# A change to a kernel

A Trainium2 kernel in raw Bass. Each change is traced through the code before it is run; then its result is given, and at the end why.

## The inputs

From the reference program:

~~~python
kernel_name = 'mk_decoder_preln_d1_seqx_r4_3f988f'
~~~

The reference program's inputs, by name, type and shape:

~~~text
x: float32 [4, 512, 512]
ctx_1024: float32 [4, 512, 256]
L0_attn_Wq: float32 [512, 512]
L0_attn_Wk: float32 [512, 512]
L0_attn_Wv: float32 [512, 512]
L0_attn_Wo: float32 [512, 512]
L0_xattn_Wq: float32 [128, 256]
L0_xattn_bq: float32 [128]
L0_xattn_Wk: float32 [128, 256]
L0_xattn_bk: float32 [128]
L0_ffn_gate_W_packed: int32 [4096, 256]
L0_ffn_gate_scales: float32 [4096, 16]
L0_ffn_up_W_packed: int32 [4096, 256]
L0_ffn_up_scales: float32 [4096, 16]
L0_ffn_down_W_packed: int32 [512, 2048]
L0_ffn_down_scales: float32 [512, 128]
~~~

## The kernel

This version passes the check below. Parts that the changes do not touch are left out, as marked.

~~~python
from contextlib import ExitStack
import numpy as np
import concourse.bass as bass
from concourse import mybir
F32 = mybir.dt.float32
F16 = mybir.dt.float16
I32 = mybir.dt.int32
U32 = mybir.dt.uint32
I16 = mybir.dt.int16
U8 = mybir.dt.uint8
ALU = mybir.AluOpType
ACT = mybir.ActivationFunctionType
AX = mybir.AxisListType
RMAX = bass.bass_isa.ReduceOp.max
P = 128
B, T, D = 4, 512, 512
HEADS, DH = 16, 32
C, DX = 256, 128
F = 4096
QBLOCK = 32
TT = T // P
KT = D // P
HG = HEADS // 4
UNITS = HG * TT
NB = F // 256
HALF = 768
EPS = 1e-5
XS = 2.0 ** 11
QS = 2.0 ** -18
AS = 2.0 ** 14
TOP = 127 + 12
CAP = 127 + 60
LUT = 2.0 ** 14
NEG = -3.0e38
WEIGHTS = ("q", "k", "v", "o")
SG, SU, SD = 4, 5, 6
class Steps:
    def __init__(self, eng, sem, base, per):
        self.eng, self.sem, self.base, self.per, self.k = eng, sem, base, per, 0
    def mark(self, ins):
        ins.then_inc(self.sem, 1)
        self.k += 1
    def settle(self):
        self.eng.wait_ge(self.sem, self.base + self.k)
    def end(self):
        assert self.k == self.per, (self.k, self.per)
def decoder_layer(nc, x, ctx_1024, Wq, Wk, Wv, Wo, xWq, xbq, xWk, xbk, gate_p, gate_s, up_p, up_s, down_p, down_s, out):
    with ExitStack() as ctx:
        def sem(name):
            return ctx.enter_context(nc.semaphore(name))
        def psum(name, shape, dt):
            return ctx.enter_context(nc.psum_tensor(name, shape, dt))
        def keep(name, shape, dt):
            return ctx.enter_context(nc.sbuf_tensor(name, shape, dt))
        packed_t = nc.dram_tensor("packed_t", (2 * NB, P, HALF), I16, kind="Internal").ap()
        scale_t = nc.dram_tensor("scale_t", (2 * NB, 8, HALF), F32, kind="Internal").ap()
        qk_dram = nc.dram_tensor("qk_dram", (2, 2, D, T), F16, kind="Internal").ap()
        xf_dram = nc.dram_tensor("xf_dram", (B, P, 2 * KT * T), F16, kind="Internal").ap()
        bank = [psum(f"bank{i}", [P, 512], F32) for i in range(8)]
        X = keep("X", [P, B * TT, D], F32)
        fac = keep("fac", [P, 7], F32)
        ifac = keep("ifac", [P, 7], F32)
        col = keep("col", [P, 12], F32)
        C_EXP, C_NEXP, C_O, C_G, C_I, C_OUT, C_SG, C_SU, C_SD = (col[:, i:i + 1] for i in range(9))
        tmpc = keep("tmpc", [P, 4], F32)
        first = ExitStack()
        def sb(name, shape, dt):
            return first.enter_context(nc.sbuf_tensor(name, shape, dt))
        w_split = sb("w_split", [P, 4, 2, KT, D], F16)
        prob = sb("prob", [P, 2, 4, T], F32)
        qk = sb("qk", [P, 4, 2, T], F16)
        xt = sb("xt", [P, 2, KT, T], F16)
        c_in = sb("c_in", [P, TT, C], F32)
        stack = sb("stack", [P, 2, HEADS, T], F16)
        prob_t = sb("prob_t", [P, 2, 4, T], F32)
        V = sb("V", [P, TT, D], F32)
        v_beyond = sb("v_beyond", [P, TT - 1, D], F32)
        w_raw = stack[:].rearrange("p a h t -> p (a h t)").bitcast(F32).rearrange("p (w k n) -> p w k n", w=4, k=KT)
        xn = sb("xn", [P, TT, D], F32)
        o_t = sb("o_t", [P, 2, HG, T], F16)
        att_t = sb("att_t", [P, 2, KT, T], F16)
        c_t = prob_t[:, 0, 0:2, :]
        qk_x = prob_t[:, 1, 0:2, :]
        e_p = prob[:, 1, :, :]
        xw_t = sb("xw_t", [P, 2, 2, DX], F32)
        xb = sb("xb", [P, 2], F32)
        o_sum = sb("o_sum", [P, T], F32)
        den = sb("den", [P, 2, 4], F32)
        den_all = sb("den_all", [P, 2, 4], F32)
        r_col = sb("r_col", [P, 2, 4], F32)
        r_den = sb("r_den", [P, 2, P], F32)
        e_zero = sb("e_zero", [P, 2, 4], F32)
        v_zero = sb("v_zero", [P, 2, P], F32)
        mask = sb("mask", [P, T], F32)
        ident = sb("ident", [P, P], F32)
        ident16 = sb("ident16", [P, P], F16)
        ones = V[:].rearrange("p t d -> p (t d)")[:, 0:T]
        o_raw = o_t[:].rearrange("p a h t -> p (a h t)").bitcast(F32)
        gs_in = o_raw[:, 0:1024].rearrange("p (i n k) -> p i n k", i=2, k=D // QBLOCK)
        ds_in = o_raw[:, 1024:1536].rearrange("p (t k) -> p t k", t=KT)
        gu_st = [X[0:16, 2 * TT:4 * TT].rearrange("p t d -> p (t d)"),
                 prob_t[0:16].rearrange("p a j t -> p (a j t)")]
        d_st = v_beyond[:, 0]
        xw = v_beyond[:, 1].rearrange("p (i c) -> p i c", i=2)
        most = sb("most", [P, 7], F32)
        most_all = sb("most_all", [P, 7], F32)
        expo = sb("expo", [P, 2, 7], I32)
        pk_in = sb("pk_in", [P, 6, C], I32)
        pk_16 = sb("pk_16", [P, 6, C], F16)
        pk_t = sb("pk_t", [P, 2, HALF], I16)
        st6 = sb("st6", [P, TT, 6], F32)
        mv = sb("mv", [P, TT, 2], F32)
        var = sb("var", [P, TT], F32)
        rs = sb("rs", [P, 2, TT], F32)
        rsi = sb("rsi", [P, TT], I32)
        mx = sb("mx", [P, 2, 4], F32)
        nmx = sb("nmx", [P, 2, 4], F32)
        x_nm = sb("x_nm", [P, 4], F32)
        x_den = sb("x_den", [P, 4], F32)
        x_rden = sb("x_rden", [P, 4], F32)
        first.close()
        second = ExitStack()
        def sb2(name, shape, dt):
            return second.enter_context(nc.sbuf_tensor(name, shape, dt))
        ring = sb2("ring", [P, 8, 2, 2, HALF], F16)
        pk_in2 = sb2("pk_in2", [P, 2, HALF], I16)
        sc_in = sb2("sc_in", [P, 2, HALF], F32)
        bits = sb2("bits", [P, HALF // 2], U32)
        codes = sb2("codes", [P, 2, HALF // 2], U32)
        w_full = sb2("w_full", [P, 2, HALF], F32)
        xf = sb2("xf", [P, 2, 2, KT, T], F16)
        g_sb = sb2("g_sb", [P, 2, T], F32)
        sq = sb2("sq", [P, 2, T], F32)
        cube = sb2("cube", [P, 2, T], F32)
        th = sb2("th", [P, 2, T], F32)
        gel = sb2("gel", [P, 2, T], F32)
        inter = sb2("inter", [P, 2, T], F32)
        hid = sb2("hid", [P, 2, 2, T], F16)
        second.close()
        ld_w = [sem(f"ld_w{w}") for w in range(4)]
        ld_s, ld_x0, ld_x, ld_small = (sem(n) for n in ("ld_s", "ld_x0", "ld_x", "ld_small"))
        ld_ctx, ld_pk = sem("ld_ctx"), sem("ld_pk")
        const_ones, const_done = sem("const_ones"), sem("const_done")
        most_done, all_done, fac_step = sem("most_done"), sem("all_done"), sem("fac_step")
        w_hi, w_lo = sem("w_hi"), sem("w_lo")
        st_full, st_out, st_scaled, st_stored, sd_stored = (sem(n) for n in ("st_full", "st_out", "st_scaled", "st_stored", "sd_stored"))
        xw_full, xw_done = sem("xw_full"), sem("xw_done")
        ln_step = [sem(f"ln{i}_step") for i in range(3)]
        ln_done = [sem(f"ln{i}_done") for i in range(3)]
        spread_full = [sem(f"spread{i}_full") for i in range(3)]
        spread_hi = [sem(f"spread{i}_hi") for i in range(3)]
        spread_lo = [sem(f"spread{i}_lo") for i in range(3)]
        qkv_full, qk_hi, qk_lo, v_out = (sem(n) for n in ("qkv_full", "qk_hi", "qk_lo", "v_out"))
        vb_full, vb_out, e_zero_done, v_zero_done = (sem(n) for n in ("vb_full", "vb_out", "e_zero_done", "v_zero_done"))
        stacked = [sem(f"stacked{i}") for i in range(4)]
        s_full, max_done, shift_done, exp_done = (sem(n) for n in ("s_full", "max_done", "shift_done", "exp_done"))
        qk_in, t_full = [sem(f"qk_in{i}") for i in range(4)], sem("t_full")
        pt_act, pt_dve, av_done, o_done, o_hi, o_lo = (sem(n) for n in ("pt_act", "pt_dve", "av_done", "o_done", "o_hi", "o_lo"))
        den_done, rcol_done, r_full, rden_out = (sem(n) for n in ("den_done", "rcol_done", "r_full", "rden_out"))
        wo_full, x1_done, mix_full, x2_done = (sem(n) for n in ("wo_full", "x1_done", "mix_full", "x2_done"))
        ct_full, ct_done, qkx_full, qkx_done = (sem(n) for n in ("ct_full", "ct_done", "qkx_full", "qkx_done"))
        en_full, en_max, en_exp, en_step, att_full, att_hi, att_lo = (
            sem(n) for n in ("en_full", "en_max", "en_exp", "en_step", "att_full", "att_hi", "att_lo"))
        pk_conv, pk_full, pk_out0, pk_out1, pk_stored = (sem(n) for n in ("pk_conv", "pk_full", "pk_out0", "pk_out1", "pk_stored"))
        xf_stored = sem("xf_stored")
        in_pk, in_xf = [sem("in_pk0"), sem("in_pk1")], [sem("in_xf0"), sem("in_xf1")]
        dq_step, dq_full, dq_hi, dq_lo = (sem(n) for n in ("dq_step", "dq_full", "dq_hi", "dq_lo"))
        g_full, u_full, g_out, sq_out, cube_out, th_out = (sem(n) for n in ("g_full", "u_full", "g_out", "sq_out", "cube_out", "th_out"))
        gel_out, int_out, hid_hi, hid_lo, down_done, acc_full, acc_out = (
            sem(n) for n in ("gel_out", "int_out", "hid_hi", "hid_lo", "down_done", "acc_full", "acc_out"))
        out_stored, passed = sem("out_stored"), sem("passed")
        LN_PARTS = 2 * TT + 3 + 9 + TT
        ROWS = 4 * UNITS
        wide = [(i + 1) * P for i in range(TT)]
        def turn_slot(h):
            return h + 2 * (max(0, h - 2) // 16) + max(0, h // 4 - 1)
        def pack_slot(r, half):
            return (turn_slot(16 * r + 17) + 1 if r < HG - 1 else recip_slot(UNITS - 2) + 1) + half
        def recip_slot(u):
            return turn_slot(4 * u + 7) + 1 if u < UNITS - 1 else pack_slot(HG - 1, 1) + 1
        def turn_bank(slot):
            return bank[(4, 5, 7)[slot % 3]]
        def turn_read(n, slot):
            for u in range(UNITS):
                if slot == recip_slot(u):
                    return rden_out, n * UNITS + u + 1
                for j in range(4):
                    if slot == turn_slot(4 * u + j):
                        return (pt_act, n * 3 * UNITS + 3 * u + j + 1) if j < 3 else (pt_dve, n * UNITS + u + 1)
            r, half = next((r, half) for r in range(HG) for half in range(2) if slot == pack_slot(r, half))
            return (pk_out0, pk_out1)[half], n * (NB // B) + r + 1
        AHEAD = 3
        AT_RECIP, AT_DIVIDE, AT_OUT = 9, 12, 0
        AT_SUMS, AT_TURNED, AT_RECIPROCALS = 1, 3, 2
        def beyond_units(n, u):
            return n * HG * (TT - 1) + u // TT * (TT - 1) + min(u % TT + 1, TT - 1)
        def alone(eng, sem, value):
            eng.wait_ge(sem, value)
            eng.sem_inc(passed, 1)
        def walk(body):
            def run(eng):
                with eng.Fori(0, B - 1) as n:
                    body(n, False)
                body(B - 1, True)
            return run
        block = ctx.enter_context(nc.Block())
        @block.sync
        def _(sp):
            sp.sem_inc(xf_stored, 16)
            sp.dma_start(X[:, 0:TT, :], x[0].rearrange("(t p) d -> p t d", p=P)).then_inc(ld_x0, 16)
            for i, src in enumerate((gate_s, up_s)):
                sp.dma_start(gs_in[:, i].rearrange("p (n r) k -> p n (r k)", r=2),
                             src.rearrange("(n p r) k -> p n (r k)", p=P, r=2)).then_inc(ld_s, 16)
            sp.dma_start(ds_in[:], down_s.rearrange("(t p) k -> p t k", p=P)).then_inc(ld_s, 16)
            for w, src in enumerate((Wq, Wk, Wv, Wo)):
                sp.dma_start(w_raw[:, w], src.rearrange("(k p) n -> p k n", p=P)).then_inc(ld_w[w], 16)
            for i, (w, bv) in enumerate(((xWq, xbq), (xWk, xbk))):
                sp.dma_start(xw[:, i], w).then_inc(ld_small, 16)
                sp.dma_start(xb[:, i:i + 1], bv.rearrange("(p a) -> p a", a=1)).then_inc(ld_small, 16)
            def load_x(b):
                sp.dma_start(X[:, b * TT:(b + 1) * TT, :], x[b].rearrange("(t p) d -> p t d", p=P)).then_inc(ld_x, 16)
            def load_ctx(n):
                if not isinstance(n, int) or n > 0:
                    sp.wait_ge(ct_full, n * 2)
                sp.dma_start(c_in[:], ctx_1024[n].rearrange("(t p) c -> p t c", p=P) if isinstance(n, int)
                             else ctx_1024[bass.ds(n, 1)].rearrange("a (t p) c -> p (a t) c", p=P)).then_inc(ld_ctx, 16)
            def stack_heads(n, groups):
                def fetch(g):
                    c, which = g // 2, g % 2
                    sp.wait_ge(qk_in[g % 4], n * 32 + 16 * (g // 4) + 16)
                    for part in range(4):
                        hl = part % 2 if which == 0 else part // 2
                        sp.dma_start(stack[32 * part:32 * part + 32, which, 4 * c:4 * c + 4, :],
                                     qk_dram[which, hl, P * c:P * c + P, :].rearrange("(j d) t -> d j t", d=DH)).then_inc(stacked[g % 4], 16)
                for g in groups:
                    c, which = g // 2, g % 2
                    sp.wait_ge(qk_lo, n * 2 * HG + g + 1)
                    sp.dma_start(qk_dram[which, :, P * c:P * c + P, :].rearrange("a p t -> p a t"), qk[:, g % 4]).then_inc(qk_in[g % 4], 16)
                    if g > groups[0]:
                        fetch(g - 1)
                fetch(groups[-1])
            load_ctx(0)
            load_x(1)
            def store_scales(i):
                sp.wait_ge(st_scaled, i + 1)
                for kk in range(2):
                    hb, piece = (0, kk) if i == 0 else (kk, 2 * (1 - kk))
                    dst = scale_t.rearrange("(n a) k c -> k n a c", a=2)[:, :, hb, 256 * piece:256 * piece + 256]
                    sp.dma_start(dst, gu_st[i][8 * kk:8 * kk + 8, :].rearrange("k (n c) -> k n c", n=NB)).then_inc(st_stored, 16)
            sp.wait_ge(w_lo, 4)
            stack_heads(0, (0, 1, 2, 3))
            store_scales(0)
            store_scales(1)
            stack_heads(0, (4, 5, 6, 7))
            sp.wait_ge(st_stored, 16 * 4)
            for b in range(2, B):
                load_x(b)
            sp.wait_ge(st_scaled, 3)
            for nb in range(NB):
                sp.dma_start(scale_t[2 * nb + 1, :, 256:768], d_st[8 * nb:8 * nb + 8, :]).then_inc(sd_stored, 16)
            def load_half(hb, slot, ready):
                sp.dma_start(pk_in2[:, slot], packed_t[bass.ds(hb, 1)].rearrange("a p c -> p (a c)")).then_inc(in_pk[ready], 16)
                rows = scale_t[bass.ds(hb, 1)]
                sp.dma_start(sc_in[:, slot], bass.AP(rows.tensor, rows.offset, [[HALF, 8], [0, 16], [1, HALF]])).then_inc(in_pk[ready], 16)
            def load_xf(b, slot, ready):
                sp.dma_start(xf[:, slot].rearrange("p a k t -> p (a k t)"),
                             xf_dram[bass.ds(b, 1)].rearrange("a p c -> p (a c)")).then_inc(in_xf[ready], 16)
            def store_xf(n):
                sp.wait_ge(spread_lo[2], (n + 1) * KT)
                sp.dma_start(xf_dram[bass.ds(n, 1)].rearrange("a p c -> p (a c)"),
                             o_t[:].rearrange("p a k t -> p (a k t)")).then_inc(xf_stored, 16)
            def load_packed(nb):
                for i, src in enumerate((gate_p, up_p)):
                    rows = src.rearrange("(n p r) w -> n p r w", p=P, r=2)
                    sp.dma_start(pk_in[:, 2 * i:2 * i + 2, :], rows[bass.ds(nb, 1)].rearrange("a p r w -> p (a r) w")).then_inc(ld_pk, 16)
                cols = down_p.rearrange("(t p) (n w) -> n p t w", p=P, w=P)
                sp.dma_start(pk_in[:, 4:6, :].rearrange("p a (b w) -> p (a b) w", w=P),
                             cols[bass.ds(nb, 1)].rearrange("a p t w -> p (a t) w")).then_inc(ld_pk, 16)
            def body(n, last):
                first_nb = n * (NB // B)
                load_packed(first_nb)
                if not last:
                    load_ctx(n + 1)
                else:
                    sp.wait_ge(sd_stored, 16 * NB)
                    sp.wait_ge(v_out, B * TT)
                    load_half(0, 0, 0)
                    load_half(1, 1, 1)
                for r in range(NB // B):
                    nb = first_nb + r
                    if r + 1 < NB // B:
                        sp.wait_ge(pk_conv, 6 * nb + 6)
                        load_packed(nb + 1)
                    sp.wait_ge(pk_out0, nb + 1)
                    sp.dma_start(packed_t[bass.ds(2 * nb, 1)].rearrange("a p c -> p (a c)"), pk_t[:, 0]).then_inc(pk_stored, 16)
                    sp.wait_ge(pk_out1, nb + 1)
                    sp.dma_start(packed_t[bass.ds(2 * nb + 1, 1)].rearrange("a p c -> p (a c)"), pk_t[:, 1]).then_inc(pk_stored, 16)
                    if last and r == 1:
                        sp.wait_ge(dq_full, 1)
                        load_half(2, 0, 0)
                sp.wait_ge(pk_stored, 32 * (first_nb + NB // B))
                if not last:
                    stack_heads(n + 1, range(2 * HG))
                else:
                    sp.wait_ge(s_full, B * ROWS)
                    load_xf(0, 0, 0)
                    sp.wait_ge(dq_full, 2)
                    load_half(3, 1, 1)
                if not last:
                    store_xf(n)
            walk(body)(sp)
            def mlp_loads(i2, odd, dequant, nxt):
                it = 2 * i2 + odd
                if dequant:
                    sp.wait_ge(dq_full, it + 3)
                    load_half(it + 4, odd, odd)
                if nxt:
                    if not isinstance(it, int) or it > 0:
                        sp.wait_ge(down_done, 4 * it - 1 + 1)
                    load_xf((it + 1) % B, 1 - odd, 1 - odd)
            def store(it):
                sp.wait_ge(acc_out, it + 1)
                sp.dma_start(out[it % B].rearrange("(t p) d -> p t d", p=P), X[:, (it % B) * TT:(it % B + 1) * TT, :]).then_inc(out_stored, 16)
            mlp_loads(0, 0, True, True)
            store_xf(B - 1)
            sp.wait_ge(xf_stored, 16 * B + 16)
            mlp_loads(0, 1, True, True)
            with sp.Fori(1, 14) as i2:
                mlp_loads(i2, 0, True, True)
                mlp_loads(i2, 1, True, True)
            for it in range(28, 32):
                mlp_loads(it // 2, it % 2, False, it < 31)
                if it > 28:
                    store(it - 1)
            store(31)
            sp.wait_ge(out_stored, 16 * B)
        @block.gpsimd
        def _(pool):
            nc.gpsimd.memset(ones[:], 1.0).then_inc(const_ones, 1)
            pool.wait_ge(const_ones, 1)
            nc.gpsimd.affine_select(out=mask[:], in_=ones[:], compare_op=ALU.is_ge, fill=0.0, base=3 * P,
                                    pattern=[[-1, T]], channel_multiplier=1).then_inc(const_done, 1)
            nc.gpsimd.affine_select(out=ident[:], in_=ones[:, 0:P], compare_op=ALU.is_equal, fill=0.0, base=0,
                                    pattern=[[-1, P]], channel_multiplier=1).then_inc(const_done, 1)
            nc.gpsimd.affine_select(out=ident16[:], in_=ones[:, 0:P], compare_op=ALU.is_equal, fill=0.0, base=0,
                                    pattern=[[-1, P]], channel_multiplier=1).then_inc(const_done, 1)
            pool.wait_ge(most_done, 7)
            nc.gpsimd.partition_all_reduce(most_all[:], most[:], P, RMAX).then_inc(all_done, 1)
            pool.wait_ge(fac_step, FAC_STEPS)
            pool.wait_ge(st_out, 17)
            for scales, factor in ((gu_st[0], C_SG[0:16]), (gu_st[1], C_SU[0:16]), (d_st[:], C_SD)):
                nc.gpsimd.tensor_scalar(scales, scales, factor, None, ALU.mult).then_inc(st_scaled, 1)
            def dequant_part(hb, part):
                what, nib = part // 2, part % 2
                if part == 0:
                    pool.wait_ge(dq_step, hb * 6 + 6)
                    if hb > 0:
                        pool.wait_ge(dq_lo, hb)
                full, head, tail = w_full[:, nib], ring[:, hb, 0, nib], ring[:, hb, 1, nib]
                if what == 0:
                    ins, done = nc.gpsimd.tensor_tensor(full, codes[:, nib].bitcast(F16), sc_in[:, hb % 2], ALU.mult), dq_full
                elif what == 1:
                    pool.wait_ge(dq_full, hb + 1)
                    ins, done = nc.gpsimd.tensor_copy(head, full), dq_hi
                else:
                    pool.wait_ge(dq_hi, hb + 1)
                    ins, done = nc.gpsimd.tensor_tensor(tail, full, head, ALU.subtract), dq_lo
                if nib == 1:
                    ins.then_inc(done, 1)
            def convert(nb, r, a):
                if a == 0:
                    if r > 0:
                        pool.wait_ge(pk_full, 2 * nb)
                    alone(pool, ld_pk, (nb + 1) * 48)
                nc.gpsimd.tensor_copy(pk_16[:, a], pk_in[:, a].bitcast(U8).rearrange("p (c four) -> p c four", four=4)[:, :, 0]).then_inc(pk_conv, 1)
            def masked_values(n, u):
                hg, i = u // TT, u % TT
                if u >= 2:
                    pool.wait_ge(av_done, n * UNITS + u - 1)
                if u == 0:
                    pool.wait_ge(vb_out, n * (TT - 1) + TT - 1)
                pool.wait_ge(e_zero_done, beyond_units(n, u))
                nc.gpsimd.tensor_tensor(v_zero[:, u % 2].rearrange("p (j d) -> p j d", j=4),
                                        v_beyond[:, i, P * hg:P * hg + P].rearrange("p (j d) -> p j d", j=4),
                                        e_zero[:, u % 2, :].unsqueeze(2).to_broadcast([P, 4, DH]), ALU.mult).then_inc(v_zero_done, 1)
            def out_tail(n, hg):
                pool.wait_ge(o_hi, n * HG + hg + 1)
                nc.gpsimd.tensor_tensor(o_t[:, 1, hg, :], o_sum[:], o_t[:, 0, hg, :], ALU.subtract).then_inc(o_lo, 1)
            beside = {4: (0, 0), 5: (0, 1), 8: (0, 2), 9: (0, 3), 12: (0, 4), 13: (0, 5)}
            def body(n, last):
                for u in range(UNITS):
                    r, i = u // TT, u % TT
                    if i == 2 and r > 0:
                        out_tail(n, r - 1)
                    if i < TT - 1:
                        masked_values(n, u)
                    if i > 1:
                        for a in range(3 * i - 6, 3 * i - 3):
                            convert(n * (NB // B) + r, r, a)
                    if last and u in beside:
                        dequant_part(*beside[u])
                if last:
                    for hb in (1, 2, 3):
                        for part in (0, 1, 4, 5):
                            dequant_part(hb, part)
            walk(body)(pool)
        @block.tensor
        def _(pe):
            def three(o, lhs, rhs, first, stop):
                pe.matmul(o, lhs(0), rhs(0), start=first, stop=False)
                pe.matmul(o, lhs(0), rhs(1), start=False, stop=False)
                return pe.matmul(o, lhs(1), rhs(0), start=False, stop=stop)
            def spread(st, n, banks):
                for k in range(KT):
                    for t in range(TT):
                        if st < 2:
                            src = xn[:, t, P * k:P * k + P]
                        else:
                            src = xn[:, t, 256 * (k // 2) + k % 2:256 * (k // 2) + 256:2]
                        mm = pe.transpose(bank[banks + k][:, P * t:P * t + P], src, ident[:])
                    mm.then_inc(spread_full[st], 1)
            def qkv(n, groups):
                for g in groups:
                    bk = bank[g % 4]
                    if g == 0:
                        pe.wait_ge(spread_lo[0], n * KT + KT)
                    if isinstance(n, int) and n == 0 and g in (0, 1, 8):
                        pe.wait_ge(w_lo, 3 if g == 8 else g + 1)
                    if g >= 4:
                        pe.wait_ge(qk_lo, n * 8 + min(g - 3, 8))
                    for k in range(KT):
                        if g < 8:
                            w, c = g % 2, g // 2
                            mm = three(bk[:], lambda a: w_split[:, w, a, k, P * c:P * c + P], lambda a: xt[:, a, k, :], k == 0, k == KT - 1)
                        else:
                            t = g - 8
                            mm = three(bk[:], lambda a: xt[:, a, k, P * t:P * t + P], lambda a: w_split[:, 2, a, k, :], k == 0, k == KT - 1)
                    mm.then_inc(qkv_full, 1)
            def scores(n, u, j):
                hg, i = u // TT, u % TT
                if i == 0 and j == 0:
                    for g in (2 * hg, 2 * hg + 1):
                        pe.wait_ge(stacked[g % 4], n * 128 + 64 * (g // 4) + 64)
                if u > 0:
                    pe.wait_ge(exp_done, n * ROWS + 4 * (u - 1) + j + 1)
                elif j == 3:
                    pe.wait_ge(vb_out, n * (TT - 1) + TT - 1)
                h = 4 * hg + j
                pe.matmul(bank[j][:, 0:wide[i]], stack[:, 0, h, P * i:P * i + P], stack[:, 1, h, 0:wide[i]],
                          start=True, stop=True).then_inc(s_full, 1)
            def turn(n, u, j):
                i, slot = u % TT, turn_slot(4 * u + j)
                pe.wait_ge(exp_done, n * ROWS + 4 * u + j + 1)
                if slot == 0:
                    pe.wait_ge(att_lo, n * KT + KT)
                if slot >= 3:
                    pe.wait_ge(*turn_read(n, slot - 3))
                for k in range(wide[i] // P):
                    mm = pe.transpose(turn_bank(slot)[:, P * k:P * k + P], prob[:, u % 2, j, P * k:P * k + P], ident[:])
                mm.then_inc(t_full, 1)
# ... lines 461 to 477 left out
            def recips(n, u):
                slot = recip_slot(u)
                pe.wait_ge(*turn_read(n, slot - 3))
                pe.wait_ge(rcol_done, n * UNITS + u + 1)
                for j in range(4):
                    mm = pe.matmul(turn_bank(slot)[32 * j:32 * j + 32, 0:P], r_col[:, u % 2, j:j + 1].to_broadcast([P, DH]), ident[:], start=True, stop=True)
                mm.then_inc(r_full, 1)
            def out_proj(n):
                pe.wait_ge(o_lo, n * HG + HG)
                pe.wait_ge(pk_out0, (n + 1) * (NB // B))
                pe.wait_ge(pk_out1, (n + 1) * (NB // B))
                for t in range(TT):
                    for k in range(KT):
                        mm = three(bank[4 + t][:], lambda a: o_t[:, a, k, P * t:P * t + P], lambda a: w_split[:, 3, a, k, :], k == 0, k == KT - 1)
                    mm.then_inc(wo_full, 1)
            def mix(n):
                pe.wait_ge(spread_lo[1], n * KT + KT)
                pe.wait_ge(att_lo, n * KT + KT)
                for t in range(TT):
                    for k in range(KT):
                        mm = three(bank[4 + t][:], lambda a: o_t[:, a, k, P * t:P * t + P], lambda a: att_t[:, a, k, :], k == 0, k == KT - 1)
                    mm.then_inc(mix_full, 1)
            def context_in(n):
                pe.wait_ge(ld_ctx, n * 16 + 16)
                for cc in range(2):
                    for t in range(TT):
                        mm = pe.transpose(bank[4 + cc][:, P * t:P * t + P], c_in[:, t, P * cc:P * cc + P], ident[:])
                    mm.then_inc(ct_full, 1)
            def context_qk(n):
                pe.wait_ge(ct_done, n * 2 + 2)
                for i in range(2):
                    for cc in range(2):
                        mm = pe.matmul(bank[6 + i][:], xw_t[:, cc, i, :], c_t[:, cc, :], start=(cc == 0), stop=(cc == 1))
                    mm.then_inc(qkx_full, 1)
            def value_sum(n, m):
                if m == 0:
                    pe.wait_ge(v_out, n * TT + TT)
                else:
                    pe.wait_ge(vb_out, n * (TT - 1) + m)
                pe.matmul(bank[3][:], mask[:, 0:P], V[:, TT - 1 - m, :], start=True, stop=True).then_inc(vb_full, 1)
            def energies(n):
                pe.wait_ge(qkx_done, n * 2 + 2)
                for m in range(TT):
                    pe.matmul(bank[4 + m][:], qk_x[:, 0, P * m:P * m + P], qk_x[:, 1, :], start=True, stop=True).then_inc(en_full, 1)
            def context_out(n, pieces):
                pe.wait_ge(en_step, n * 5 + 5)
                for k in pieces:
                    for m in range(TT):
                        mm = pe.transpose(bank[4 + k][:, P * m:P * m + P], e_p[:, m, P * k:P * k + P], ident[:])
                    mm.then_inc(att_full, 1)
            def repack(n, r):
                nb = n * (NB // B) + r
                pe.wait_ge(pk_conv, 6 * nb + 6)
                for half in range(2):
                    pe.wait_ge(*turn_read(n, pack_slot(r, half) - 3))
                    bk = turn_bank(pack_slot(r, half))[:].bitcast(F16)
                    tiles = [[(0, 0), (1, 0)], [(0, 1), (1, 1)], [(2, 0), (3, 0)]] if half == 0 else \
                            [[(2, 1), (3, 1)], [(4, 0), (4, 1)], [(5, 0), (5, 1)]]
                    for q in range(3):
                        for e, (a, w) in enumerate(tiles[q]):
                            mm = pe.transpose(bk[:, 256 * q + P * e:256 * q + P * e + P], pk_16[:, a, P * w:P * w + P], ident16[:])
                    mm.then_inc(pk_full, 1)
            def gate_up(it, par, s):
# ... lines 541 to 546 left out
                for which in range(2):
# ... lines 548 to 551 left out
                    for k in range(KT):
                        kk, nib = k // 2, k % 2
                        if which == 0:
                            off, at = 0, 256 * kk
                        else:
                            off, at = (0, 512) if kk == 0 else (1, 0)
                        slot = g4 + 2 * nbl + off
                        def w(a):
                            if isinstance(slot, int):
                                return ring[:, slot, a, nib, at + P * r:at + P * r + P]
                            return ring[:, bass.ds(slot, 1), a, nib, at + P * r:at + P * r + P].rearrange("p a c -> p (a c)")
# ... lines 563 to 571 left out
                def w(a):
                    if isinstance(slot, int):
                        return ring[:, slot, a, r, 256:768]
                    return ring[:, bass.ds(slot, 1), a, r, 256:768].rearrange("p a c -> p (a c)")
# ... lines 576 to 578 left out
            def iteration(it, par, nxt, begun=1):
                for s in range(4):
                    if s + 1 < begun:
                        pass
                    elif s < 3:
                        gate_up(it, par, s + 1)
                    elif nxt:
                        gate_up(it + 1, 1 - par, 0)
                    down(it, par, s)
            def turn_scales():
                for g in range(17):
                    if g >= 4:
                        pe.wait_ge(st_out, g - 3)
                    for e in range(4):
                        o = bank[4 + g % 4][0:16, P * e:P * e + P] if g < 16 else bank[4][:, P * e:P * e + P]
                        mm = pe.transpose(o, gs_in[:, g // 8, 4 * (g % 8) + e, :] if g < 16 else ds_in[:, e, :], ident[:])
                    mm.then_inc(st_full, 1)
            def turn_context_weights():
                pe.wait_ge(ld_small, 64)
                pe.wait_ge(st_out, 17)
                for cc in range(2):
                    for i in range(2):
                        mm = pe.transpose(bank[5][:, 256 * cc + P * i:256 * cc + P * i + P], xw[:, i, P * cc:P * cc + P], ident[:])
                mm.then_inc(xw_full, 1)
# ... lines 603 to 658 left out
                    scores(n, 0, j)
                for u in range(UNITS):
                    for j in range(4):
                        if u + 1 < UNITS:
                            scores(n, u + 1, j)
                        turn(n, u, j)
                        if j == 3 and u > 0:
                            recips(n, u - 1)
                            values(n, u - 1)
                        if j == 1 and u % TT == 0 and u > 0:
                            repack(n, u // TT - 1)
                repack(n, HG - 1)
                recips(n, UNITS - 1)
                if not last:
                    pe.wait_ge(ln_done[0], (n + 2) * TT)
                    pe.wait_ge(exp_done, (n + 1) * ROWS)
                    spread(0, n + 1, 0)
                values(n, UNITS - 1)
                between(n, True, not last)
            walk(body)(pe)
            pe.wait_ge(x2_done, B * TT)
            iteration(0, 0, True, begun=3)
            gate_up(1, 1, 1)
            pe.wait_ge(ln_done[2], B * TT)
            pe.wait_ge(acc_out, 1)
            spread(2, B - 1, 4)
            pe.wait_ge(spread_lo[2], B * KT)
            iteration(1, 1, True, begun=2)
            with pe.Fori(1, 15) as i2:
                iteration(2 * i2, 0, True)
                iteration(2 * i2 + 1, 1, True)
            iteration(30, 0, True)
            iteration(31, 1, False)
        @block.scalar
        def _(act):
            def spread_heads(st, n, banks):
                dst = xt if st == 0 else o_t
                for k in range(KT):
                    act.wait_ge(spread_full[st], n * KT + k + 1)
                    nc.scalar.activation(dst[:, 0, k, :], bank[banks + k][:], ACT.Copy, scale=XS).then_inc(spread_hi[st], 1)
            def qkv_heads(n, groups):
                for g in groups:
                    act.wait_ge(qkv_full, n * 12 + g + 1)
                    if g < 8:
                        if g >= 4:
                            act.wait_ge(qk_in[g % 4], n * 32 + 16)
                        elif not isinstance(n, int) or n > 0:
                            act.wait_ge(qk_in[g % 4], n * 32)
                        nc.scalar.activation(qk[:, g % 4, 0, :], bank[g % 4][:], ACT.Copy, scale=QS).then_inc(qk_hi, 1)
                    else:
                        nc.scalar.copy(V[:, g - 8, :], bank[g % 4][:]).then_inc(v_out, 1)
            def exp(n, u, j):
                i = u % TT
                act.wait_ge(shift_done, n * ROWS + 4 * u + j + 1)
                if u >= 2:
                    act.wait_ge(t_full, n * ROWS + 4 * (u - 2) + j + 1)
                nc.scalar.activation(prob[:, u % 2, j, 0:wide[i]], bank[j][:, 0:wide[i]], ACT.Exp,
                                     bias=nmx[:, u % 2, j:j + 1], accum_out=den[:, u % 2, j:j + 1]).then_inc(exp_done, 1)
            def exp_zero(n, u):
                if u >= 2:
                    act.wait_ge(den_done, beyond_units(n, u - 2))
                    act.wait_ge(v_zero_done, beyond_units(n, u - 2))
                act.wait_ge(shift_done, n * ROWS + 4 * u + 4)
                nc.scalar.activation(e_zero[:, u % 2, :], nmx[:, u % 2, :], ACT.Exp).then_inc(e_zero_done, 1)
            def turned(n, u, j):
                i = u % TT
                act.wait_ge(t_full, n * ROWS + 4 * u + j + 1)
                if u >= 2:
                    act.wait_ge(av_done, n * UNITS + u - 1)
                nc.scalar.copy(prob_t[:, u % 2, j, 0:wide[i]], turn_bank(turn_slot(4 * u + j))[:, 0:wide[i]]).then_inc(pt_act, 1)
            def recip_out(n, u):
                act.wait_ge(r_full, n * UNITS + u + 1)
                if u >= 2:
                    act.wait_ge(o_done, n * UNITS + u - 1)
                nc.scalar.copy(r_den[:, u % 2, :], turn_bank(recip_slot(u))[:, 0:P]).then_inc(rden_out, 1)
            def out_head(n, hg):
                act.wait_ge(o_done, n * UNITS + 4 * hg + 4)
                if hg == 0:
                    act.wait_ge(xf_stored, n * 16 + 16)
                nc.scalar.copy(o_t[:, 0, hg, :], o_sum[:]).then_inc(o_hi, 1)
            def repacked(n, r):
                nb = n * (NB // B) + r
                act.wait_ge(pk_full, 2 * nb + 1)
                if r > 0:
                    act.wait_ge(pk_stored, 32 * nb)
                nc.scalar.copy(pk_t[:, 0], turn_bank(pack_slot(r, 0))[:].bitcast(F16)[:, 0:HALF]).then_inc(pk_out0, 1)
            def context_in(n):
                if isinstance(n, int) and n == 0:
                    act.wait_ge(st_stored, 16 * 4)
                for cc in range(2):
                    act.wait_ge(ct_full, n * 2 + cc + 1)
                    nc.scalar.copy(c_t[:, cc, :], bank[4 + cc][:]).then_inc(ct_done, 1)
            def context_qk(n):
                for i in range(2):
                    act.wait_ge(qkx_full, n * 2 + i + 1)
                    nc.scalar.activation(qk_x[:, i, :], bank[6 + i][:], ACT.Identity, bias=xb[:, i:i + 1]).then_inc(qkx_done, 1)
            def energy_exp(n):
                for m in range(TT):
                    act.wait_ge(en_max, n * TT + m + 1)
                    nc.scalar.activation(e_p[:, m, :], bank[4 + m][:], ACT.Exp, bias=x_nm[:, m:m + 1],
                                         accum_out=x_den[:, m:m + 1]).then_inc(en_exp, 1)
            def value_sum_out(n):
                if isinstance(n, int) and n == 0:
                    act.wait_ge(sd_stored, 16 * NB)
                act.wait_ge(vb_full, n * (TT - 1) + 1)
                nc.scalar.copy(v_beyond[:, TT - 2, :], bank[3][:]).then_inc(vb_out, 1)
            def context_heads(n):
                for k in range(KT):
                    act.wait_ge(att_full, n * KT + k + 1)
                    nc.scalar.copy(att_t[:, 0, k, :], bank[4 + k][:]).then_inc(att_hi, 1)
            def dequant(hb, slot):
                act.wait_ge(dq_full, hb + 1)
                nc.scalar.copy(ring[:, slot, 0] if isinstance(slot, int) else ring[:, bass.ds(slot, 1), 0].rearrange("p a b c -> p (a b) c"),
                               w_full[:]).then_inc(dq_hi, 1)
            def gate(it, s):
                q = s % 2
                step = 4 * it + s
                early = isinstance(it, int) and it == 0 and s < 2
                act.wait_ge(g_full, step + 1)
                if not early:
                    act.wait_ge(gel_out, step - 1)
                nc.scalar.activation(g_sb[:, q], bank[2 * q][:], ACT.Copy, scale=C_G).then_inc(g_out, 1)
                if not early:
                    act.wait_ge(cube_out, step - 1)
                nc.scalar.activation(sq[:, q], bank[2 * q][:], ACT.Square, scale=C_G).then_inc(sq_out, 1)
                act.wait_ge(cube_out, step + 1)
                nc.scalar.activation(th[:, q], cube[:, q], ACT.Tanh, scale=GELU_A * GELU_B).then_inc(th_out, 1)
                act.wait_ge(int_out, step + 1)
                if not early:
                    act.wait_ge(down_done, step - 1)
                nc.scalar.copy(hid[:, q, 0], inter[:, q]).then_inc(hid_hi, 1)
            def between(n, prev, nxt):
                if nxt:
                    qkv_heads(n + 1, (0, 1, 2, 3, 4, 5))
                else:
                    for hb in (1, 2, 3):
                        dequant(hb, hb)
                    gate(0, 0)
                if prev:
                    spread_heads(1, n, 4)
                if nxt:
                    qkv_heads(n + 1, (6, 7))
                    context_in(n + 1)
                    qkv_heads(n + 1, (8,))
                    context_qk(n + 1)
                    qkv_heads(n + 1, (9,))
                    energy_exp(n + 1)
                    qkv_heads(n + 1, (10,))
                if prev and nxt:
                    spread_heads(2, n, 4)
                if nxt:
                    qkv_heads(n + 1, (11,))
                    value_sum_out(n + 1)
                    for j in range(AHEAD):
                        exp(n + 1, 0, j)
                    context_heads(n + 1)
            for g in range(17):
                act.wait_ge(st_full, g + 1)
                dst, src = (gu_st[g // 8][:, 512 * (g % 8):512 * (g % 8) + 512], bank[4 + g % 4][0:16, :]) if g < 16 else (d_st[:], bank[4][:])
                nc.scalar.copy(dst, src).then_inc(st_out, 1)
            spread_heads(0, 0, 0)
            act.wait_ge(xw_full, 1)
            nc.scalar.copy(xw_t[:].rearrange("p a b c -> p (a b c)"), bank[5][:]).then_inc(xw_done, 1)
            act.wait_ge(fac_step, 4)
            for w in range(4):
                nc.scalar.activation(w_split[:, w, 0], w_raw[:, w], ACT.Copy, scale=fac[:, w:w + 1]).then_inc(w_hi, 1)
            act.wait_ge(ld_small, 64)
            between(-1, False, True)
            def body(n, last):
                for u in range(UNITS):
                    for j in range(4):
                        if u == 1 and j == 0:
                            act.wait_ge(att_full, n * KT + KT)
                        if u > 0 or j >= AHEAD:
                            exp(n, u, j)
                        if j == 3 and u % TT < TT - 1:
                            exp_zero(n, u)
# ... lines 836 to 856 left out
            def iteration(it, deq, nxt):
                for s in range(4):
                    if s < 3:
                        gate(it, s + 1)
                    elif nxt:
                        gate(it + 1, 0)
                    if s == 0 and deq:
                        if not isinstance(it, int) or it > 0:
                            act.wait_ge(down_done, 4 * it)
                        dequant(it + 4, (it + 4) % 8)
# ... lines 867 to 882 left out
        def _(dve):
# ... lines 884 to 914 left out
            def norm(st, n):
                for part in range(LN_PARTS):
                    norm_part(st, n, part)
            def spread_tails(st, n, banks):
                dst = xt if st == 0 else o_t
                for k in range(KT):
                    dve.wait_ge(spread_hi[st], n * KT + k + 1)
                    nc.vector.scalar_tensor_tensor(dst[:, 1, k, :], bank[banks + k][:], XS, dst[:, 0, k, :],
                                                   ALU.mult, ALU.subtract).then_inc(spread_lo[st], 1)
            def qkv_tails(n, groups):
                for g in groups:
                    dve.wait_ge(qk_hi, n * 8 + g + 1)
                    nc.vector.scalar_tensor_tensor(qk[:, g % 4, 1, :], bank[g % 4][:], QS, qk[:, g % 4, 0, :],
                                                   ALU.mult, ALU.subtract).then_inc(qk_lo, 1)
            def row_max(n, u, j):
                i = u % TT
                alone(dve, s_full, n * ROWS + 4 * u + j + 1)
                nc.vector.tensor_tensor_reduce(out=bank[j][:, 0:wide[i]], in0=bank[j][:, 0:wide[i]],
                                               in1=mask[:, P * (3 - i):P * (3 - i) + wide[i]], scale=C_EXP,
                                               scalar=0.0 if i < TT - 1 else NEG, op0=ALU.mult, op1=ALU.max,
                                               accum_out=mx[:, u % 2, j:j + 1]).then_inc(max_done, 1)
            def shift(n, u, j):
                dve.wait_ge(max_done, n * ROWS + 4 * u + j + 1)
                nc.vector.tensor_scalar(nmx[:, u % 2, j:j + 1], mx[:, u % 2, j:j + 1], -1.0, None, ALU.mult).then_inc(shift_done, 1)
            def turned(n, u):
                i = u % TT
                dve.wait_ge(t_full, n * ROWS + 4 * u + 4)
                if u >= 2:
                    dve.wait_ge(av_done, n * UNITS + u - 1)
                nc.vector.tensor_copy(prob_t[:, u % 2, 3, 0:wide[i]], turn_bank(turn_slot(4 * u + 3))[:, 0:wide[i]]).then_inc(pt_dve, 1)
            def all_tokens(n, u):
                i = u % TT
                if i < TT - 1:
                    dve.wait_ge(exp_done, n * ROWS + 4 * u + 4)
                    dve.wait_ge(e_zero_done, beyond_units(n, u))
                    nc.vector.scalar_tensor_tensor(den_all[:, u % 2, :], e_zero[:, u % 2, :], float(T - wide[i]), den[:, u % 2, :],
                                                   ALU.mult, ALU.add).then_inc(den_done, 1)
            def reciprocals(n, u):
                if u % TT < TT - 1:
                    dve.wait_ge(den_done, beyond_units(n, u))
                    sums = den_all
                else:
                    dve.wait_ge(exp_done, n * ROWS + 4 * u + 4)
                    sums = den
                nc.vector.reciprocal(r_col[:, u % 2, :], sums[:, u % 2, :]).then_inc(rcol_done, 1)
            def divide(n, u):
                hg, i = u // TT, u % TT
                if i == 0 and hg > 0:
                    dve.wait_ge(o_hi, n * HG + hg)
                    dve.wait_ge(o_lo, n * HG + hg)
                dve.wait_ge(rden_out, n * UNITS + u + 1)
                dve.wait_ge(av_done, n * UNITS + u + 1)
                nc.vector.scalar_tensor_tensor(o_sum[:, P * i:P * i + P], bank[6][:, P * (u % 2):P * (u % 2) + P], QS, r_den[:, u % 2, :],
                                               ALU.mult, ALU.mult).then_inc(o_done, 1)
            def out_tail(n, hg):
                dve.wait_ge(o_hi, n * HG + hg + 1)
                nc.vector.tensor_tensor(o_t[:, 1, hg, :], o_sum[:], o_t[:, 0, hg, :], ALU.subtract).then_inc(o_lo, 1)
            def repacked(n, r):
                nb = n * (NB // B) + r
                dve.wait_ge(pk_full, 2 * nb + 2)
                if r > 0:
                    dve.wait_ge(pk_stored, 32 * nb)
                nc.vector.tensor_copy(pk_t[:, 1], turn_bank(pack_slot(r, 1))[:].bitcast(F16)[:, 0:HALF]).then_inc(pk_out1, 1)
            def residual(n, full, banks, factor, done):
                for t in range(TT):
                    dve.wait_ge(full, n * TT + t + 1)
                    at = n * TT + t
                    xv = X[:, at, :] if isinstance(at, int) else X[:, bass.ds(at, 1), :].rearrange("p a d -> p (a d)")
                    nc.vector.scalar_tensor_tensor(xv, bank[banks + t][:], factor, xv, ALU.mult, ALU.add).then_inc(done, 1)
                alone(dve, done, n * TT + TT)
            def context(n):
                for m in range(TT):
                    dve.wait_ge(en_full, n * TT + m + 1)
                    nc.vector.tensor_reduce(x_nm[:, m:m + 1], bank[4 + m][:], AX.X, ALU.max, negate=True).then_inc(en_max, 1)
                dve.wait_ge(en_exp, n * TT + TT)
                nc.vector.reciprocal(x_rden[:], x_den[:]).then_inc(en_step, 1)
                dve.wait_ge(en_step, n * 5 + 1)
                for m in range(TT):
                    nc.vector.tensor_scalar(e_p[:, m, :], e_p[:, m, :], x_rden[:, m:m + 1], AS, ALU.mult, ALU.mult).then_inc(en_step, 1)
            def value_sum_out(n, m):
                dve.wait_ge(vb_full, n * (TT - 1) + m + 1)
                dve.wait_ge(vb_out, n * (TT - 1) + m)
                nc.vector.tensor_tensor(v_beyond[:, TT - 2 - m, :], bank[3][:], v_beyond[:, TT - 1 - m, :], ALU.add).then_inc(vb_out, 1)
            def context_tails(n, pieces):
                for k in pieces:
                    dve.wait_ge(att_hi, n * KT + k + 1)
                    nc.vector.tensor_tensor(att_t[:, 1, k, :], bank[4 + k][:], att_t[:, 0, k, :], ALU.subtract).then_inc(att_lo, 1)
# ... lines 1002 to 1108 left out
            steps.settle()
            def pair(dst, a, s, b):
                steps.mark(nc.vector.scalar_tensor_tensor(dst, a, s, b, ALU.mult, ALU.mult))
            def one(dst, a, s):
                steps.mark(nc.vector.tensor_scalar(dst, a, s, None, ALU.mult))
            f = lambda i: fac[:, i:i + 1]
            r = lambda i: ifac[:, i:i + 1]
# ... lines 1116 to 1120 left out
            pair(tmpc[:, 0:1], r(SG), 2.0 ** 34, r(SU))
            one(C_SG, f(SG), LUT)
            one(C_SU, f(SU), LUT)
            one(C_SD, f(SD), LUT)
            steps.settle()
            steps.mark(nc.vector.tensor_tensor(C_OUT, tmpc[:, 0:1], r(SD), ALU.mult))
# ... lines 1127 to 1172 left out
            def add_out(it):
                dve.wait_ge(down_done, 4 * it + 4)
                for t in range(TT):
                    at = (it % B) * TT + t
                    xv = X[:, at, :] if isinstance(at, int) else X[:, bass.ds(at, 1), :].rearrange("p a d -> p (a d)")
                    ins = nc.vector.scalar_tensor_tensor(xv, bank[4 + t][:], C_OUT, xv, ALU.mult, ALU.add)
                ins.then_inc(acc_out, 1)
            def iteration(it, par, deq, nxt):
                for s in range(4):
                    if s < 3:
                        gate(it, s + 1)
                    elif nxt:
                        gate(it + 1, 0)
                    if s == 0 and deq:
                        dequant(it + 4, (it + 4) % 8, par)
                add_out(it)
# ... lines 1189 to 1210 left out
FAC_STEPS = 6 + 10
GELU_A = 0.7978845608028654
GELU_B = 0.044715
_INS = ["x", "ctx_1024", "L0_attn_Wq", "L0_attn_Wk", "L0_attn_Wv", "L0_attn_Wo", "L0_xattn_Wq", "L0_xattn_bq",
        "L0_xattn_Wk", "L0_xattn_bk", "L0_ffn_gate_W_packed", "L0_ffn_gate_scales", "L0_ffn_up_W_packed",
        "L0_ffn_up_scales", "L0_ffn_down_W_packed", "L0_ffn_down_scales"]
_OUTS = [((4, 512, 512), "float32")]
def kernel(**inputs):
# ... lines 1219 to 1224 left out
    for name in _INS:
        a = _np.ascontiguousarray(inputs[name])
        arrays[f"in_{name}_dram"] = a
        args.append(nc.dram_tensor(f"in_{name}_dram", a.shape, _mybir.dt.from_np(a.dtype), kind="ExternalInput").ap())
    for i, (shape, dtype) in enumerate(_OUTS):
        dt = _mybir.dt.from_np(_np.dtype(dtype))
        args.append(nc.dram_tensor(f"out_{i}_dram", shape, dt, kind="ExternalOutput").ap())
# ... lines 1232 to 1236 left out
~~~

## The check

Each version is built for the chip and then run in the instruction-level simulator with its race detector on. The run must end, and the outputs must be finite and agree with the reference within bounds. A version can fail by a data race, a semaphore race, a deadlock, NaN or inf, wrong values, a read of memory that it has not written, or a refusal by the build. The simulator fills memory that was never written with NaN and refuses most reads of bytes that still belong to an earlier tile.

## Change 1, to the kernel above

~~~diff
--- before.py
+++ after.py
@@ -242,16 +242,16 @@
             load_ctx(0)
             load_x(1)
             def store_scales(i):
-                sp.wait_ge(st_scaled, i + 1)
+                sp.wait_ge(st_scaled, 2 - i)
                 for kk in range(2):
                     hb, piece = (0, kk) if i == 0 else (kk, 2 * (1 - kk))
                     dst = scale_t.rearrange("(n a) k c -> k n a c", a=2)[:, :, hb, 256 * piece:256 * piece + 256]
                     sp.dma_start(dst, gu_st[i][8 * kk:8 * kk + 8, :].rearrange("k (n c) -> k n c", n=NB)).then_inc(st_stored, 16)
             sp.wait_ge(w_lo, 4)
             stack_heads(0, (0, 1, 2, 3))
-            store_scales(0)
             store_scales(1)
             stack_heads(0, (4, 5, 6, 7))
+            store_scales(0)
             sp.wait_ge(st_stored, 16 * 4)
             for b in range(2, B):
                 load_x(b)
@@ -348,7 +348,7 @@
             nc.gpsimd.partition_all_reduce(most_all[:], most[:], P, RMAX).then_inc(all_done, 1)
             pool.wait_ge(fac_step, FAC_STEPS)
             pool.wait_ge(st_out, 17)
-            for scales, factor in ((gu_st[0], C_SG[0:16]), (gu_st[1], C_SU[0:16]), (d_st[:], C_SD)):
+            for scales, factor in ((gu_st[1], C_SU[0:16]), (gu_st[0], C_SG[0:16]), (d_st[:], C_SD)):
                 nc.gpsimd.tensor_scalar(scales, scales, factor, None, ALU.mult).then_inc(st_scaled, 1)
             def dequant_part(hb, part):
                 what, nib = part // 2, part % 2
@@ -744,7 +744,7 @@
                 nc.scalar.copy(pk_t[:, 0], turn_bank(pack_slot(r, 0))[:].bitcast(F16)[:, 0:HALF]).then_inc(pk_out0, 1)
             def context_in(n):
                 if isinstance(n, int) and n == 0:
-                    act.wait_ge(st_stored, 16 * 4)
+                    act.wait_ge(st_stored, 16 * 2)
                 for cc in range(2):
                     act.wait_ge(ct_full, n * 2 + cc + 1)
                     nc.scalar.copy(c_t[:, cc, :], bank[4 + cc][:]).then_inc(ct_done, 1)
~~~

### Trace

1. Hunks, in order.
 - `store_scales(i)` waits `st_scaled` for `2 - i` instead of `i + 1`.
 - Sync order becomes `store_scales(1)`, `stack_heads(0, (4, 5, 6, 7))`, `store_scales(0)`. Touched: `gu_st`, `scale_t`, `st_stored`.
 - GpSimd scales `gu_st[1]`, then `gu_st[0]`, then `d_st`.
 - Scalar `context_in(0)` waits `st_stored` 32 instead of 64 before writing `c_t`.

2. Do the scaling counts still name the right buffers? After the swap, the first `.then_inc(st_scaled, 1)` belongs to `gu_st[1]` with `C_SU[0:16]`, the second to `gu_st[0]` with `C_SG[0:16]`, and the third to `d_st`. `store_scales(1)` waits for 1 and `store_scales(0)` waits for 2. Could value 1 come from another instruction? Completion of one Pool instruction does not hold back the next across Q7 cores. Each increment nevertheless needs all eight cores, and each core takes its shares in order, so the second cannot complete before the first. Factors still match their buffers, and the later `sp.wait_ge(st_scaled, 3)` still covers `d_st`.

3. Destinations: i = 1 gives (hb, piece) = (0, 2) and (1, 0). i = 0 gives (0, 0) and (0, 1). These column ranges of `scale_t` are 512:768 of even halves, 0:256 of odd halves, and 0:512 of even halves. They are disjoint from each other and from `[2 * nb + 1, :, 256:768]`. The formulas did not change, so order does not affect the data.

4. What does the lower Scalar wait protect? `c_t = prob_t[:, 0, 0:2, :]` overlaps `gu_st[1]`, which is `prob_t[0:16]`. `gu_st[0]` is in `X[0:16, 2 * TT:4 * TT]` and is not written by `context_in`, `context_qk` or later `prob_t` users. Only the two DMAs of `store_scales(1)` must have finished, and those contribute 2 × 16 = 32. The amount fits.

5. Can 32 be met by a mixture of the first pair and `store_scales(0)`'s pair? Scalar passes head 7 and waits at `context_in`. Sync may meanwhile finish `stack_heads` and issue the second pair on the same semaphore. Nothing waits on `st_stored` between the pairs, so this looks like a semaphore race.

6. The commands between them settle more than step 5 credits. After `store_scales(1)`, groups 4 to 7 each issue a `qk_dram` store from `qk[:, g % 4]`, and `fetch(g)` waits `qk_in[g % 4]` at 32. Each store's SBUF side has 128 partitions. Its DRAM side is `a p t -> p a t`, also 128 outermost, giving k = 16. "DMA: Bandwidth & Descriptors" in the Trainium skill states that the semaphore increment is a strongly ordered write, landing only after every earlier write from that SDMA engine. The scale stores have 8 outermost rows on both sides, hence k = 8, and run on engines that the k = 16 store also uses.

7. So, when `qk_in[0]` reaches 32 for group 4, all 16 engines have landed their earlier scale data and increments. The last fetch waits similarly on `qk_in[3]`. Only then does Sync issue `store_scales(0)`. The first pair therefore supplies exactly 32 before any increment of the second pair. A later k = 1 DMA would not give this; these stores are not k = 1. The same reasoning is what separates `fetch(0)` from `fetch(4)` on `stacked[0]`, where the tensor engine waits for 64 out of 128 increments. How the detector represents this ordering is not stated, leaving some residual doubt.

8. Does the new position deadlock? Groups 4 to 7 need `qk_lo` 5, 6, 7, 8. Scalar produces heads 4, 5 and 6, 7 before `context_in(0)`, with waits `qk_in[g % 4]` at 16, supplied by the first `stack_heads`. None of these needs `st_stored`. `store_scales(1)` depends on `st_scaled` 1, reached after `fac_step` and `st_out` 17. Thus Sync reaches `store_scales(0)`, and `st_stored` reaches 64.

9. Is `gu_st[0]` overwritten before its delayed store? `load_x(2)` and `load_x(3)` still follow `sp.wait_ge(st_stored, 16 * 4)`. `load_x(1)` writes tiles 4 to 7, while `gu_st[0]` holds 8 to 15. `residual(0)` writes only 0 to 3. Later consumers of `scale_t` use `load_half`, issued on Sync after the 64 wait and the `sd_stored` wait. Delay does not expose unwritten scales.

10. The tensor and Vector sections of `between` are left out, as is the start of `norm_part`; no unseen dependency is assumed. No printed consumer other than Scalar and Sync waits on `st_stored`. Space and operand shapes do not change.

11. The riskiest access is Scalar's first `c_t` copy after only 32 increments. It is closed by the `fetch` line `sp.wait_ge(qk_in[g % 4], n * 32 + 16 * (g // 4) + 16)`, which holds back the second scale pair, together with the exact 32 count of the first. The forecast is a pass; a semaphore-race report is the main alternative.

Verdict before the run: it passes the check (chance of passing: 79 in 100).

### Result

The version failed with a semaphore race.

~~~text
SemaphoreRace: SP (I-128) increments semaphore 120:st_stored from 32 to 48 and is not ordered after Activation (I-5668)'s wait for it >= 32, which can be met by SP (I-97) (incremented it to 16), SP (I-98) (incremented it to 32) and also by SP (I-98) (incremented it to 32) and this update: on hardware the wait may pass after either.
~~~

## Trying a fix

Step 5 found it: the update from 32 to 48 (I-128) belongs to `store_scales(0)`, and neither Scalar's wait for 32 (I-5668) nor a wait on I-97 and I-98 precedes it. A Sync wait on `st_stored` for 32 before that call supplies the order.

~~~diff
--- before.py
+++ after.py
@@ -252,4 +252,5 @@
             store_scales(1)
             stack_heads(0, (4, 5, 6, 7))
+            sp.wait_ge(st_stored, 16 * 2)
             store_scales(0)
             sp.wait_ge(st_stored, 16 * 4)
~~~

At the new wait only the two DMAs of `store_scales(1)` have been issued on `st_stored`, so 32 means both have landed. Every later increment follows the increments that Scalar's wait counts, which is enough without following that wait itself. Sync needs nothing from Scalar's `context_in`, so no deadlock appears. The remaining risk is a fault that the first report hid, such as one in the left-out lines; it looks small. Chance of passing: 92 in 100.

The patched version passed the check.

The passing run confirms that the added wait settles the reported race. The patched version was not run on a chip. The patch cures the fault that the check reported and keeps the reordering and Scalar's wait for 32. It gives up any overlap between the first scale pair and the second. Steps 6 and 7 would have that pair landed already, which the run does not test.

## Why change 1 failed

For a wait for at least a count, an increment that the wait did not count is safe when it is ordered after the wait, or after the increments that the wait counted. The checker's settled behaviour gives this rule. Before the change, Scalar waited for the total of all four stores, so no increment was left uncounted.

Harm on a chip is unclear: by the Trainium skill's rule in step 6, the first pair may already have landed.

The trace in hindsight. Step 5 found the exposure. Step 7 closed it: "The first pair therefore supplies exactly 32 before any increment of the second pair." That used the completion of other DMAs, seen through `qk_in`, as proof about increments of `st_stored`. It relied on the check crediting strongly ordered writes across DMAs, although step 7 itself conceded that this was not stated.

Two absences could be read before the run: Sync has no `wait_ge` on `st_stored` between the pairs, and step 8 shows that what Sync needs from Scalar comes before `context_in(0)`. The patched version fills the first.

Step 7's comparison with `stacked[0]` proves nothing about this pair, since what the check relied on there is not shown. The count in step 4 and the buffer reasoning in step 9 hold. Step 11 repeated the unsupported closure.

To carry over. When a change lowers a wait on a DMA semaphore from the full total to a partial count, look for what orders each increment that the wait does not count after the wait itself, or after the increments that it counts. A wait for the same count on the issuing engine, before the next increment is issued, is one way to get the second order. Completion of other DMAs on another semaphore did not satisfy this check.
